# A change to a kernel

A Trainium2 kernel in raw Bass. Each change is traced through the code before it is run; then its result is given, and at the end why.

## The inputs

The reference program's inputs, by name, type and shape:

~~~text
x: float32 [1, 128, 128]
ctx_1024: float32 [1, 2048, 128]
mask_Bx1x1xS2_if1: int32 [1, 1, 1, 2048]
L0_xattn_w_sim: float32 [384]
L0_xattn_b_sim: float32 [1]
L0_xattn_W_qv: float32 [512, 128]
L0_xattn_b_qv: float32 [128]
L0_attn_Wq: float32 [128, 128]
L0_attn_bq: float32 [128]
L0_attn_Wk: float32 [128, 128]
L0_attn_bk: float32 [128]
L0_attn_Wv: float32 [128, 128]
L0_attn_bv: float32 [128]
L0_attn_Wo: float32 [128, 128]
L0_attn_bo: float32 [128]
L0_ffn_q_w: float32 [128, 128]
L0_ffn_q_b: float32 [128]
L0_ffn_k_w: float32 [128, 64]
L0_ffn_k_b: float32 [64]
L0_ffn_v_w: float32 [128, 64]
L0_ffn_v_b: float32 [64]
L0_ffn_o_w: float32 [128, 128]
L0_ffn_o_b: float32 [128]
L0_ffn_router_w: float32 [128, 8]
L0_ffn_router_b: float32 [8]
L0_ffn_w1: float32 [8, 128, 256]
L0_ffn_b1: float32 [8, 256]
L0_ffn_w2: float32 [8, 256, 128]
L0_ffn_b2: float32 [8, 128]
L1_xattn_Wq: float32 [128, 128]
L1_xattn_bq: float32 [128]
L1_xattn_Wk: float32 [128, 128]
L1_xattn_bk: float32 [128]
L1_xattn_Wv: float32 [128, 128]
L1_xattn_bv: float32 [128]
L1_xattn_Wo: float32 [128, 128]
L1_xattn_bo: float32 [128]
L1_attn_qkv_weight: float32 [384, 128]
L1_attn_proj_weight: float32 [128, 128]
L1_attn_proj_bias: float32 [128]
L1_ffn_q_nw: float32 [255, 128]
L1_ffn_q_nb: float32 [255]
L1_ffn_q_w1: float32 [256, 128, 16]
L1_ffn_q_b1: float32 [256, 16]
L1_ffn_q_w2: float32 [256, 16, 128]
L1_ffn_q_b2: float32 [256, 128]
L1_ffn_k_nw: float32 [255, 128]
L1_ffn_k_nb: float32 [255]
L1_ffn_k_w1: float32 [256, 128, 16]
L1_ffn_k_b1: float32 [256, 16]
L1_ffn_k_w2: float32 [256, 16, 128]
L1_ffn_k_b2: float32 [256, 128]
L1_ffn_v_nw: float32 [255, 128]
L1_ffn_v_nb: float32 [255]
L1_ffn_v_w1: float32 [256, 128, 16]
L1_ffn_v_b1: float32 [256, 16]
L1_ffn_v_w2: float32 [256, 16, 128]
L1_ffn_v_b2: float32 [256, 128]
L1_ffn_f_nw: float32 [255, 128]
L1_ffn_f_nb: float32 [255]
L1_ffn_f_w1: float32 [256, 128, 16]
L1_ffn_f_b1: float32 [256, 16]
L1_ffn_f_w2: float32 [256, 16, 128]
L1_ffn_f_b2: float32 [256, 128]
L2_xattn_W_q: float32 [128, 128]
L2_xattn_W_k: float32 [128, 128]
L2_xattn_W_v: float32 [128, 128]
L2_xattn_W_o: float32 [128, 128]
L2_xattn_b_o: float32 [128]
L2_attn_Wqkv: float32 [384, 128]
L2_attn_Wout: float32 [128, 128]
L2_attn_Wpos: float32 [16, 4]
L2_attn_coeffs: float32 [4, 101]
L2_ffn_ln1_scale: float32 [128]
L2_ffn_ln1_bias: float32 [128]
L2_ffn_w_qkv: float32 [128, 384]
L2_ffn_b_qkv: float32 [384]
L2_ffn_w_attnproj: float32 [128, 128]
L2_ffn_b_attnproj: float32 [128]
L2_ffn_ln2_scale: float32 [128]
L2_ffn_ln2_bias: float32 [128]
L2_ffn_w_gate: float32 [128, 8]
L2_ffn_b_gate: float32 [8]
L2_ffn_w_fc: float32 [8, 128, 512]
L2_ffn_b_fc: float32 [8, 512]
L2_ffn_w_fcproj: float32 [8, 512, 128]
L2_ffn_b_fcproj: float32 [8, 128]
L3_xattn_w_kv: float32 [128, 2048]
L3_xattn_w_q: float32 [128, 1024]
L3_xattn_w_out1: float32 [1024, 128]
L3_xattn_w_out2: float32 [128, 128]
L3_xattn_gamma: float32 [128]
L3_attn_Wq: float32 [128, 128]
L3_attn_Wk: float32 [128, 128]
L3_attn_Wv: float32 [128, 128]
L3_attn_Wm1: float32 [32, 128]
L3_attn_bm1: float32 [32]
L3_attn_Wm2: float32 [16, 32]
L3_attn_bm2: float32 [16]
L3_attn_Wproj: float32 [128, 128]
L3_attn_Wfc: float32 [512, 128]
L3_attn_Wcp: float32 [128, 512]
L3_ffn_conf_w: float32 [8, 128]
L3_ffn_conf_b: float32 [8]
L3_ffn_gate_w: float32 [8, 512, 128]
L3_ffn_up_w: float32 [8, 512, 128]
L3_ffn_down_w: float32 [8, 128, 512]
L3_ffn_wealth: float32 [8]
~~~

## The kernel

This version passes the check below. Parts that the changes do not touch are left out, as marked.

~~~python
from contextlib import ExitStack
import numpy as np
import concourse.bass as bass
from concourse import mybir
F32 = mybir.dt.float32
BF16 = mybir.dt.bfloat16
F32R = mybir.dt.float32r
I32 = mybir.dt.int32
ALU = mybir.AluOpType
ACT = mybir.ActivationFunctionType
AX = mybir.AxisListType
P = 128
CTX = 2048
KT_N = CTX // P
BANK = 512
NB = CTX // BANK
H = 16
# ... lines 18 to 35 left out
SHOWN = 105
# ... lines 37 to 75 left out
        self.sem, self.order, self.value, self.taken = sem, [], {}, 0
    def plan(self, *names):
        for n in names:
            assert n not in self.value, n
            self.order.append(n)
            self.value[n] = len(self.order)
    def at(self, name):
        return self.value[name]
    def now(self, name):
        assert self.order[self.taken] == name, (self.order[self.taken], name)
        self.taken += 1
        return 1
def build(nc, dram, out, scratch):
    ctx = ExitStack()
    with ctx:
# ... lines 91 to 94 left out
        ps = ctx.enter_context(nc.psum_tensor("banks", [P, 8, BANK], F32))
        tiles = {n: sb("p_" + n, [P, width(PACKS[n])]) for n in ("first", "const", "cols", "w_a")}
        rows_t = sb("p_rows", [P, width(ROWS)])
        REG = 8192
# ... lines 99 to 126 left out
        half = sb("half", [P, 2])
# ... lines 128 to 139 left out
        small = sb("small", [P, 64])
# ... lines 141 to 146 left out
        nmax = sb("nmax", [P, H])
# ... lines 148 to 157 left out
        rooted = sb("rooted", [P, 2])
# ... lines 159 to 162 left out
        at = {}
# ... lines 164 to 197 left out
        ctx_hi = over("ctx_hi", [P, CTX], region_at + 8 * REG + 4 * CTX)
        ctx_lo = over("ctx_lo", [P, CTX], region_at + 8 * REG + 8 * CTX)
# ... lines 200 to 206 left out
        T, V, A, G = (Steps(sem(n)) for n in ("tensor_steps", "vector_steps", "scalar_steps", "gpsimd_steps"))
# ... lines 208 to 211 left out
        v_link, a_link, g_link = sem("vector_link"), sem("scalar_link"), sem("gpsimd_link")
# ... lines 213 to 223 left out
        def vl(dve, ins):
            linked["v"] += 1
            ins.then_inc(v_link, 1)
            dve.wait_ge(v_link, linked["v"])
# ... lines 228 to 241 left out
        def mm(o, lhsT, rhs, start=True, stop=True):
            return nc.tensor.matmul(o, lhsT, rhs, start=start, stop=stop)
# ... lines 244 to 248 left out
        def stack_keys(sp, tag, high):
            sp.wait_ge(G.sem, G.at((tag, "low", 3)))
            for t in range(4):
                for part in range(3):
                    src = (high if part < 2 else keysT[:, :])[32 * t:32 * t + 32, :]
# ... lines 254 to 269 left out
        def _(sp):
# ... lines 271 to 315 left out
            sp.wait_ge(T.sem, T.at(("l3x", "pv", H // 2 - 1, 3)))
            load("w_l3f", region[:, 0:REG], dram["w_l3f"])
            sp.wait_ge(T.sem, T.at(("l3x", "w", H - 1)))
# ... lines 319 to 325 left out
        def table(i, func):
            nc.scalar.activation(table_at[:, i:i + 1], half[:, 0:1], func)
# ... lines 328 to 344 left out
        def norm_gpsimd(pool, tag):
            pool.wait_ge(V.sem, V.at(tag + ".var"))
            nc.gpsimd.tensor_tensor(mv[:, 3:4], mv[:, 2:3], half[:, 0:1], ALU.pow).then_inc(G.sem, G.now(tag + ".rstd"))
# ... lines 348 to 408 left out
        def self_tensor(pe, tag, first=None):
# ... lines 410 to 428 left out
            for half in range(2):
                for i, g in enumerate((half, 2 + half)):
                    taken(pe, tag, g)
                    for j in range(4):
                        v = 9 * (4 * g + j)
                        m = mm(ps[32 * j:32 * j + 32, 6 + half, i * P:(i + 1) * P], vaug[:, v:v + 32],
                               probsT[:, g, j * P:(j + 1) * P])
                m.then_inc(T.sem, T.now((tag, "U", half)))
            for bank, const, name in ((5, "places", ".sums"), (4, "place", ".fold")):
                for half in range(2):
                    steps = V if half else A
                    if bank == 5:
                        pe.wait_ge(steps.sem, steps.at((tag, "gathered", half)))
                    for i, g in enumerate((half, 2 + half)):
                        o = (2 * half + i) * P
                        m = mm(ps[:, bank, 0:P], at[const][:, 96 - 32 * g:224 - 32 * g], probs[:, 1, o:o + P],
                               half == i == 0, half == i == 1)
                m.then_inc(T.sem, T.now(tag + name))
            keep(10, 2)
        def self_vector(dve, tag):
            for g in range(4):
                dve.wait_ge(T.sem, T.at((tag, "s", g)))
                s = ps[:, g, :].rearrange("p (h t) -> p h t", h=4)
                m4 = nmax[:, 4 * g:4 * g + 4]
                m = nc.vector.tensor_reduce(m4, s, AX.X, ALU.max, negate=True)
# ... lines 454 to 469 left out
        def self_scalar(act, tag):
            for g in range(4):
                act.wait_ge(V.sem, V.at((tag, "sub", g)))
                if g % 2:
                    p = probs[:, 1, g * BANK:(g + 1) * BANK]
                    m = nc.scalar.activation(p, p, ACT.Exp)
                else:
                    for j in range(4):
                        h = 4 * g + j
                        m = nc.scalar.activation(probs[:, 1, h * P:(h + 1) * P], ps[:, g, j * P:(j + 1) * P], ACT.Exp,
                                                 bias=nmax[:, h:h + 1])
# ... lines 481 to 487 left out
        def queries_scalar(act, tag, which, scale=1.0):
# ... lines 489 to 500 left out
        def top2(dve, vals, mask):
# ... lines 502 to 506 left out
            vl(dve, nc.vector.tensor_tensor(small2[:, :], small2[:, :], at["before"], ALU.mult))
            vl(dve, nc.vector.tensor_tensor(small2[:, :], small2[:, :], small3[:, :], ALU.max))
            vl(dve, nc.vector.tensor_reduce(small3[:, 0:E], v3, AX.X, ALU.add))
# ... lines 510 to 525 left out
        def moe_tensor(pe, tag, w_in, w_gate, w_out, xT, per, between):
            ng = tag_groups[tag]
            def made(g, j):
                if w_gate is None:
                    pe.wait_ge(A.sem, A.at((tag, "a", g, j)))
                elif j in (0, 3):
# ... lines 532 to 578 left out
        def _(pool):
            nc.gpsimd.memset(one[:, :], 1.0).then_inc(G.sem, G.now("one"))
            nc.gpsimd.memset(half[:, 0:1], -0.5)
            nc.gpsimd.memset(half[:, 1:2], 0.5)
# ... lines 583 to 612 left out
        def l0x():
# ... lines 614 to 623 left out
            T.plan((tag, "t", 0), (tag, "t", 1), (tag, "pv", 0), "l0x.batt", (tag, "t", 2), (tag, "pv", 1), "l0x.bar",
                   (tag, "t", 3), (tag, "pv", 2), "l0x.y0", (tag, "pv", 3), "l0x.y")
# ... lines 626 to 631 left out
            def _(pe):
# ... lines 633 to 636 left out
                def turn(c):
                    pe.wait_ge(A.sem, A.at((tag, "x", c)))
                    if c >= 2:
                        evacuated(pe, c - 2)
                    for j in range(4):
                        m = tr(ps[:, 5 + c % 2, j * P:(j + 1) * P], probs[:, 0, (4 * c + j) * P:(4 * c + j + 1) * P])
                    m.then_inc(T.sem, T.now((tag, "t", c)))
                def weigh(c):
                    evacuated(pe, c)
                    if c == 0:
                        loaded(pe, "ctx")
                    for j in range(4):
                        t = 4 * c + j
                        m = mm(ps[:, 7, 0:P], values[:, t, 0:P], probsT[:, c, j * P:(j + 1) * P], t == 0, t == KT_N - 1)
                    m.then_inc(T.sem, T.now((tag, "pv", c)))
# ... lines 652 to 670 left out
                turn(0)
                turn(1)
                pe.wait_ge(V.sem, V.at("mask"))
                product(1, 0, xnT, True, False)
                weigh(0)
                pe.wait_ge(V.sem, V.at("l0x.row"))
                mm(batt, tC[0:1, :], one[0:1, 0:1]).then_inc(T.sem, T.now("l0x.batt"))
                turn(2)
                weigh(1)
                pe.wait_ge(V.sem, V.at("l0x.batt"))
                mm(bar, xn[:, :], s[:, 8:9]).then_inc(T.sem, T.now("l0x.bar"))
                turn(3)
                weigh(2)
                pe.wait_ge(V.sem, V.at("l0x.f"))
                product(1, 3, tF, False, True).then_inc(T.sem, T.now("l0x.y0"))
                weigh(3)
# ... lines 687 to 692 left out
            def _(dve):
# ... lines 694 to 704 left out
                nc.vector.tensor_reduce(masked_t[:, 16:17], masked_t[:, 0:16], AX.X, ALU.min).then_inc(
# ... lines 706 to 712 left out
                for b in QUARTERS:
                    dve.wait_ge(T.sem, T.at((tag, "s", b)))
                    m = nc.vector.tensor_reduce(small[:, b:b + 1], ps[:, b, :], AX.X, ALU.max)
                vl(dve, m)
                vl(dve, nc.vector.tensor_reduce(small[:, 4:5], small[:, 0:NB], AX.X, ALU.max))
                nc.vector.tensor_scalar(nmax[:, 0:1], small[:, 4:5], -1.0, None, ALU.mult).then_inc(V.sem, V.now("l0x.max"))
                nc.vector.tensor_tensor(s[:, 2:3], s[:, 1:2], small[:, 4:5], ALU.add).then_inc(V.sem, V.now("l0x.t"))
                dve.wait_ge(T.sem, T.at("l0x.row"))
                nc.vector.tensor_reduce(s[0:1, 4:5], row, AX.X, ALU.max, negate=True).then_inc(V.sem, V.now("l0x.rowmax"))
# ... lines 722 to 740 left out
                vl(dve, nc.vector.tensor_reduce(s[:, 11:12], wsum[:, :, 0], AX.X, ALU.add))
# ... lines 742 to 746 left out
                dve.wait_ge(T.sem, T.at((tag, "pv", 3)))
# ... lines 748 to 753 left out
            def _(act):
# ... lines 755 to 759 left out
                def weight(b):
                    nc.scalar.activation(probs[:, 0, b * BANK:(b + 1) * BANK], ps[:, b, :], ACT.Exp, bias=nmax[:, 0:1],
                                         accum_out=wsum[:, b, 0:1]).then_inc(A.sem, A.now((tag, "x", b)))
                weight(0)
                weight(1)
                act.wait_ge(V.sem, V.at("l0x.rowmax"))
                nc.scalar.activation(tC[0:1, :], row, ACT.Exp, bias=s[0:1, 4:5],
                                     accum_out=s[0:1, 5:6]).then_inc(A.sem, A.now("l0x.rowexp"))
                weight(2)
                weight(3)
# ... lines 770 to 773 left out
            def _(pool):
# ... lines 775 to 821 left out
                pool.wait_ge(T.sem, T.at((tag, "pv", 3)))
                nc.gpsimd.memset(values_t[:, 0:KT_N * VW].rearrange("p (u w) -> p u w", w=PW)[:, :, 16:18],
                                 1.0).then_inc(G.sem, G.now("pairs"))
        def l0a():
            tag = "l0a"
            late_plan(tag)
            T.plan("l0a.v", "l0a.qk", ("l1x", "kp", 0), ("l1x", "kp", 1))
            V.plan("l0a.v", "l0a.qk")
# ... lines 830 to 839 left out
            def _(pe):
# ... lines 841 to 847 left out
                mm(ps[:, 0, P:2 * P], xnT[:, :], at["w_l0a_k"]).then_inc(T.sem, T.now("l0a.qk"))
# ... lines 849 to 852 left out
                pe.wait_ge(V.sem, V.at("l0a.qk"))
# ... lines 854 to 864 left out
            def _(dve):
# ... lines 866 to 872 left out
                dve.wait_ge(T.sem, T.at("l0a.qk"))
# ... lines 874 to 884 left out
                nc.vector.tensor_tensor(rotated, rotated, swapped, ALU.add).then_inc(V.sem, V.now("l0a.qk"))
# ... lines 886 to 901 left out
        def l0f():
# ... lines 903 to 908 left out
            G.plan(*(("l1x", "low", b) for b in range(NB)))
# ... lines 910 to 951 left out
            def _(dve):
# ... lines 953 to 979 left out
                nc.vector.tensor_reduce(s[:, 9:10], s[:, 0:8], AX.X, ALU.add)
# ... lines 981 to 1011 left out
        def route_vector(dve, tag, bias):
# ... lines 1013 to 1015 left out
            vl(dve, nc.vector.tensor_reduce(s[:, 8:9], s[:, 56:64], AX.X, ALU.max))
# ... lines 1017 to 1054 left out
        def key_scalar(act, tag, b, bank, high, bias):
            act.wait_ge(T.sem, T.at((tag, "kp", b)))
            c = slice(b * BANK, (b + 1) * BANK)
            if bias is None:
                nc.scalar.copy(high[:, c].bitcast(F32R), ps[:, bank, :])
                m = nc.scalar.copy(keysT[:, c], ps[:, bank, :])
            else:
                nc.scalar.activation(high[:, c].bitcast(F32R), ps[:, bank, :], ACT.Identity, bias=bias)
                m = nc.scalar.activation(keysT[:, c], ps[:, bank, :], ACT.Identity, bias=bias)
            m.then_inc(A.sem, A.now((tag, "k", b)))
        def low_gpsimd(pool, tag, b, high):
            pool.wait_ge(A.sem, A.at((tag, "k", b)))
            c = slice(b * BANK, (b + 1) * BANK)
            nc.gpsimd.tensor_tensor(keysT[:, c], keysT[:, c], high[:, c], ALU.subtract).then_inc(
                G.sem, G.now((tag, "low", b)))
# ... lines 1070 to 1077 left out
        def cross(tag, before, w, scale, masked, q_bias, v_bias, o_bias, pack):
# ... lines 1079 to 1084 left out
            A.plan((tag, "high", 0), (tag, "high", 1))
# ... lines 1086 to 1093 left out
            if masked:
                G.plan((tag, "q", 1), ("l2x", "low", 0), (tag, "q", 2), ("l2x", "low", 1), (tag, "q", 3), ("l2x", "low", 2),
                       ("l2x", "low", 3))
# ... lines 1097 to 1115 left out
            hi = home[:, 3 * BANK:]
# ... lines 1117 to 1120 left out
            def score_bank(u):
                return 4 + u % 3 if u < final else (2, 3, 4, 5, 6)[(u - final) % 5]
            before_it = {u: max((v for v in range(u) if score_bank(v) == score_bank(u)), default=None) for u in range(last)}
# ... lines 1124 to 1131 left out
            def spread(engine, t):
                return engine.tensor_tensor(query_r[:, 4 * t * P:4 * (t + 1) * P].rearrange("p (h n) -> p h n", h=4),
                                            bc(hi[:, t * P:(t + 1) * P], 1, [P, 4, P]), bc(heads, 2, [P, 4, P]), ALU.mult)
            @on("pe")
            def _(pe):
# ... lines 1137 to 1155 left out
                def peak(k):
# ... lines 1157 to 1162 left out
                    if k in first:
# ... lines 1164 to 1170 left out
                        low, high = (keys[0:SHOWN, 0, b * BANK:(b + 1) * BANK] for b in (2 * a, 2 * a + 1))
                        q = query_r[0:SHOWN, h * P:(h + 1) * P]
                        mm(ps[:, 2 * i + 1, :], query_off[0:SHOWN, h * P:(h + 1) * P], low, True, False)
                        mm(ps[:, 2 * i + 1, :], q, high, False, True).then_inc(PD.sem, PD.now((tag, k)))
                        mm(ps[:, 2 * i, :], q, low).then_inc(PS.sem, PS.now((tag, h, a)))
# ... lines 1176 to 1184 left out
                def turn(q):
                    pe.wait_ge(GX.sem, GX.at((tag, q)))
                    if 0 < q < QUADS - 1:
                        pe.wait_ge(VM.sem, VM.at((tag, 4 * q + 4, 0)))
                    mm(turned(q), shifts[:, q % 2, :], ident).then_inc(PX.sem, PX.now((tag, q)))
                def score(u):
# ... lines 1191 to 1197 left out
                    mm(ps[:, score_bank(u), :], keys[0:SHOWN, q, t * P:(t + 1) * P],
                       query_r[0:SHOWN, 4 * q * P:4 * (q + 1) * P]).then_inc(PU.sem, PU.now((tag, u)))
                def weigh(u):
                    q, t = u // UNITS, u % UNITS
                    if t == 0 and q:
                        pe.wait_ge(VO.sem, VO.at((tag, q - 1)))
                    pe.wait_ge(AP_.sem, AP_.at((tag, u)))
                    for i in range(2):
                        j = 2 * (t % 2) + i
                        v = t * VW + (2 * q + i) * PW
                        o = u % HELD * BANK + 2 * i * P
                        m = mm(ps[32 * j:32 * j + 32, 7, 0:2 * P], values_t[:, v:v + 32], weighed[:, o:o + 2 * P],
                               t < 2, t >= KT_N - 2)
                    m.then_inc(PV.sem, PV.now((tag, u)))
# ... lines 1212 to 1249 left out
                turn(0)
# ... lines 1251 to 1258 left out
                for d in range(last // RUN - 2):
# ... lines 1260 to 1268 left out
                    for u in range(RUN * d, RUN * (d + 1)):
                        if u == RUN * d + RUN // 2 and c == 0 and q + 1 < QUADS:
                            turn(q + 1)
                        weigh(u)
                for half in range(2):
                    for u in range(last - RUN + 4 * half, last - RUN + 4 * half + 4):
                        score(u)
                    if half:
                        fold(QUADS - 2)
                    for u in range(last - 2 * RUN + 4 * half, last - 2 * RUN + 4 * half + 4):
                        weigh(u)
                for u in range(last - RUN, last):
                    weigh(u)
# ... lines 1282 to 1298 left out
            def _(dve):
                dve.wait_ge(V.sem, V.at(before))
                start_vector(dve, tag, o_bias, (lambda: distance_vector(dve, 3)) if masked else None)
                for i, group in enumerate(groups):
                    dve.wait_ge(A.sem, A.at((tag, "high", i)))
                    for t in group if masked else group[:1]:
                        low = hi[32:64, t * P:(t + 1 if masked else group[-1] + 1) * P]
                        o = ps[32:64, 5 if t else 4, t * P:(t + 1 if masked else group[-1] + 1) * P]
                        if masked:
                            m = nc.vector.scalar_tensor_tensor(low, o, q_bias[32:64, t:t + 1], low, ALU.add, ALU.subtract)
                        else:
                            m = nc.vector.tensor_tensor(low, o, low, ALU.subtract)
# ... lines 1311 to 1315 left out
                def peak(h, a):
# ... lines 1317 to 1325 left out
                    else:
                        nc.vector.tensor_reduce(peaks[:, h // 4 % 2, i:i + 1], ps[:, 2 * a:2 * a + 2, :], AX.XY, ALU.max,
# ... lines 1328 to 1369 left out
            def _(act):
                table(3 if masked else 4, ACT.Exp)
# ... lines 1372 to 1377 left out
                for i, group in enumerate(groups):
                    act.wait_ge(T.sem, T.at((tag, "product", i)))
                    for t in group if masked else group[:1]:
                        o = hi[0:96, t * P:(t + 1 if masked else group[-1] + 1) * P].bitcast(F32R)
# ... lines 1382 to 1385 left out
                    m.then_inc(A.sem, A.now((tag, "high", i)))
                if first:
                    act.wait_ge(V.sem, V.at((tag, "lowq", 0)))
                    act.wait_ge(G.sem, G.at(tag + ".row4"))
                    for h in range(4):
                        nc.scalar.activation(query_off[:, h * P:(h + 1) * P], hi[:, 0:P], ACT.Copy,
# ... lines 1392 to 1407 left out
                for u in range(last):
# ... lines 1409 to 1411 left out
                    nc.scalar.activation(weighed[:, u % HELD * BANK:(u % HELD + 1) * BANK], ps[:, score_bank(u), :], ACT.Exp,
                                         scale=seen[:, 0:1] if masked else scale).then_inc(AP_.sem, AP_.now((tag, u)))
            @on("pool")
            def _(pool):
                loaded(pool, "keys_" + tag)
                pool.wait_ge(G.sem, G.at(tag + ".row4") - 1)
                nc.gpsimd.memset(hi[96:128, :], 1.0 if masked else 0.0).then_inc(G.sem, G.now(tag + ".row4"))
# ... lines 1419 to 1491 left out
        def tree_plan(n, func=False):
# ... lines 1493 to 1497 left out
            if n in "qk":
# ... lines 1499 to 1504 left out
        def tree_gather_halves(pool, n, even, ready):
            i = TREES.index(n)
            rows = dram["tree1_" + n].rearrange("l (h c) -> (l h) c", h=2)
            for half, name in ((0, even), (1, ready)):
                pool.wait_ge(V.sem, V.at(name))
                at_row = leaf_no[:, 4 * (half + 1) + i:4 * (half + 1) + i + 1]
                nc.gpsimd.indirect_dma_start(leaves[n][0][:, half * HALF1:(half + 1) * HALF1], None, rows,
                                             bass.IndirectOffsetOnAxis(at_row, 0)).then_inc(
                    loads[f"leaf{half}_{n}"], 16)
# ... lines 1514 to 1534 left out
        def tree_tensor(pe, n):
# ... lines 1536 to 1539 left out
            if n in "qk":
# ... lines 1541 to 1546 left out
            elif n == "v":
# ... lines 1548 to 1596 left out
        def tree_chain(dve, n, base, between=None):
            h = units(n)
            for j in range(CHAIN):
# ... lines 1600 to 1611 left out
                elif j < CHAIN - 2:
# ... lines 1613 to 1616 left out
        def tree_scalar(act, n, first, last):
            h = units(n)
            if first == (PRODUCTS[n] * 4 if n in "qk" else SCALED[n]):
# ... lines 1620 to 1626 left out
            for j in range(first, last):
# ... lines 1628 to 1632 left out
                elif j % 4 == 3:
                    m.then_inc(A.sem, A.now(("p", n, j // 4)))
        def routes_columns(dve):
            p1, negw, lo, lw, l2w, first, last, away = (small2[:, k:k + 1] for k in range(8))
# ... lines 1637 to 1645 left out
            vl(dve, nc.vector.tensor_scalar(lo, away, negw, 2.0, ALU.mult, ALU.mult))
            vl(dve, nc.vector.tensor_tensor(lw, lo, negw, ALU.subtract))
            vl(dve, nc.vector.tensor_tensor(l2w, lw, negw, ALU.subtract))
        def routes_vector(dve, t):
            p1, negw, lo, lw, l2w = (small2[:, k:k + 1] for k in range(5))
            if t:
                vl(dve, nc.vector.tensor_scalar(lo, p1, 2.0, None, ALU.mult))
                nc.vector.tensor_scalar(lw, lo, 1.0, None, ALU.add)
                vl(dve, nc.vector.tensor_scalar(l2w, lo, 2.0, None, ALU.add))
            for c in range(2):
# ... lines 1656 to 1658 left out
                vl(dve, nc.vector.scalar_tensor_tensor(tD[:, :], leaf, lo, tD[:, :], ALU.is_ge, ALU.add))
# ... lines 1660 to 1684 left out
        def leaves_vector(dve, first, count, bank, name):
            at_leaf = leaf_at[:, first:first + count]
            vl(dve, nc.vector.tensor_reduce(at_leaf, ps[:, bank, 0:count * LEAVES].rearrange("p (n k) -> p n k", n=count),
                                            AX.X, ALU.max))
# ... lines 1689 to 1699 left out
        def l1f():
# ... lines 1701 to 1799 left out
            def _(dve):
# ... lines 1801 to 1823 left out
                for n in "qk":
# ... lines 1825 to 1827 left out
                def largest():
                    dve.wait_ge(T.sem, T.at("l1f.s"))
                    vl(dve, nc.vector.tensor_reduce(s[:, 0:1], ps[:, 0, 0:P], AX.X, ALU.max))
                    nc.vector.tensor_scalar(s[:, 1:2], s[:, 0:1], -1.0 / np.sqrt(float(P)), None,
                                            ALU.mult).then_inc(V.sem, V.now("l1f.m"))
                loaded(dve, "leaf2_v")
                tree_chain(dve, "v", tree_bias("v"), largest)
# ... lines 1835 to 1861 left out
            def _(act):
# ... lines 1863 to 1875 left out
                nc.scalar.activation(tF[:, :], ps[:, 0, 0:P], ACT.Exp, bias=s[:, 1:2], scale=float(1.0 / np.sqrt(P)),
# ... lines 1877 to 1888 left out
            def _(pool):
                pool.wait_ge(V.sem, V.at("l1f.var"))
                nc.gpsimd.tensor_tensor(roots[:, 0:2], mv[:, 2:4], half[:, 0:2], ALU.pow).then_inc(G.sem, G.now("l1f.rstd"))
                pool.wait_ge(V.sem, V.at("l1f.xx"))
                nc.gpsimd.tensor_tensor(roots[:, 3:4], roots[:, 2:3], half[:, 0:1], ALU.pow).then_inc(G.sem, G.now("l1f.xx"))
# ... lines 1894 to 1917 left out
        def l2a():
# ... lines 1919 to 1955 left out
            def _(pool):
                norm_gpsimd(pool, tag)
                pool.wait_ge(V.sem, V.at("l2a.xn"))
                gl(pool, nc.gpsimd.tensor_copy(ctx_hi[:, :], ctxT[:, :]))
                nc.gpsimd.tensor_tensor(ctx_lo[:, :], ctxT[:, :], ctx_hi[:, :].bitcast(F32),
                                        ALU.subtract).then_inc(G.sem, G.now("l3x.split"))
        def l2f():
# ... lines 1963 to 2023 left out
            def _(dve):
# ... lines 2025 to 2054 left out
                                               ALU.add).then_inc(V.sem, V.now("l2f2.h"))
                turn_vector(dve, "l2f2.h", xnT, 6)
                route_vector(dve, "l2f", at["l2f_gb"])
                dve.wait_ge(G.sem, G.at("l2f.rexp"))
                vl(dve, nc.vector.tensor_reduce(s[:, 9:10], s[:, 0:8], AX.X, ALU.add))
                vl(dve, nc.vector.reciprocal(s[:, 10:11], s[:, 9:10]))
                nc.vector.scalar_tensor_tensor(s[:, 32:40], s[:, 0:8], s[:, 10:11], s[:, 24:32], ALU.mult,
                                               ALU.mult).then_inc(V.sem, V.now("l2f.mask"))
                dve.wait_ge(T.sem, T.at("l2f.rank"))
                vl(dve, nc.vector.tensor_copy(s[:, 40:48], ps[:, 7, 0:E]))
                loaded(dve, "l2f_b2")
                for e in range(E):
                    nc.vector.tensor_scalar(perm[:, e * P:(e + 1) * P], at["iota1"], s[:, 40 + e:41 + e],
                                            s[:, 32 + e:33 + e], ALU.is_equal,
                                            ALU.mult).then_inc(V.sem, V.now(("l2f.perm", e)))
                for e in range(E):
                    dve.wait_ge(T.sem, T.at((tag, "o", (3, 3, 3, 3, 5, 5, 6, 7)[e])))
                    nc.vector.tensor_tensor(probs[:, 0, e * P:(e + 1) * P], expert(tag, e), b2rows[:, e * P:(e + 1) * P],
                                            ALU.add).then_inc(V.sem, V.now(("l2f.eo", e)))
                end_vector(dve, tag, ps[:, 6, 0:P], xb[:, :], "l2f.y")
            @on("act")
            def _(act):
                queries_scalar(act, tag, 2, float(8 ** -0.5))
                self_scalar(act, tag)
                table(1, ACT.Gelu_apprx_tanh)
                moe_scalar(act, tag, ACT.Gelu_apprx_tanh, at["l2f_bfc"])
            @on("pool")
            def _(pool):
                pool.wait_ge(V.sem, V.at("l2f.var"))
                nc.gpsimd.tensor_tensor(roots[:, 0:2], mv[:, 2:4], half[:, 0:1].broadcast_to([P, 2]), ALU.pow).then_inc(
                    G.sem, G.now("l2f.rstd"))
                norm_gpsimd(pool, "l2f2")
                route_gpsimd(pool, "l2f")
                loaded(pool, "ctx2")
                pool.wait_ge(V.sem, V.at("l2f.mask"))
                gl(pool, nc.gpsimd.tensor_copy(rows_hi[:, :], values_t[:, 0:CTX]))
                pool.wait_ge(V.sem, V.at(("l2f.perm", E - 1)))
                nc.gpsimd.tensor_tensor(rows_lo[:, :], values_t[:, 0:CTX], rows_hi[:, :].bitcast(F32),
                                        ALU.subtract).then_inc(G.sem, G.now("l3x.rows"))
        def l3x():
            tag = "l3x"
            late_plan(tag)
            T.plan(("l3x.qk", 0))
# ... lines 2098 to 2107 stand in the diff
                T.plan((tag, "t", g, 0), (tag, "t", g, 1))
                if g % 2 == 0 and g >= 4:
                    T.plan((tag, "w", g - 4), (tag, "w", g - 3))
                if more:
# ... lines 2112 to 2142 stand in the diff
                    V.plan((tag, "u", g // 2 - 1))
                V.plan((tag, "e", g, 2), (tag, "e", g, 3))
                if g % 2 and g >= 3 and more:
                    V.plan((tag, "u", g // 2 - 1))
            T.plan((tag, "pv", H // 2 - 1, 2), (tag, "pv", H // 2 - 1, 3),
                   (tag, "w", H - 2), (tag, "w", H - 1))
            V.plan((tag, "a", H - 4), (tag, "a", H - 3), (tag, "u", H // 2 - 1), (tag, "a", H - 2), (tag, "a", H - 1))
            turn_plan("l3x.1")
            T.plan("l3x.2")
            V.plan("l3xo.var")
# ... lines 2153 to 2159 stand in the diff
            def sides(g, c, of):
                return of[:, 4 * c:4 * c + 4, g % 2, :]
            def queries(k, i):
# ... lines 2163 to 2169 stand in the diff
                        m = mm(ps[:, homes[k][i], (c % 4) * P:(c % 4 + 1) * P], folded(2 * c + i), xnT[:, :])
                m.then_inc(T.sem, T.now(("l3x.qk", name)))
            def high(k, i):
                return nc.scalar.copy(of_group(query_r[:, :], k, i), queries(k, i))
            def rest(k, i):
                return nc.vector.tensor_tensor(of_group(query_lo[:, :], k, i), queries(k, i),
                                               of_group(query_r[:, :].bitcast(F32), k, i), ALU.subtract)
            @on("pe")
            def _(pe):
                keep(9, 0)
                pe.wait_ge(A.sem, A.at("l3x.folded"))
                late_tensor(pe, tag, "l2f.x")
                keep(7, 0)
                pe.wait_ge(V.sem, V.at("l3x.x0.T"))
                against_context(0, (0, 1), 0)
                keep(9, 0)
                pe.wait_ge(A.sem, A.at(("l3x.qhi", 0)))
                pe.wait_ge(G.sem, G.at("l3x.split"))
                loaded(pe, "ctx2")
# ... lines 2189 to 2218 stand in the diff
                        pe.wait_ge(V.sem, V.at((tag, "a", 2 * p - 3)))
                    o = ps[:, 6 + p % 2, 0:2 * P]
                    for c in cs:
                        pe.wait_ge(V.sem, V.at((tag, "e", 2 * p + 1, c)))
                        for t in range(4 * c, 4 * c + 4):
                            hi, lo = (of[:, t, :, :].rearrange("p a b -> p (a b)") for of in (weights_hi, weights_lo))
                            rhi, rlo = rows_hi[:, t * P:(t + 1) * P], rows_lo[:, t * P:(t + 1) * P]
                            mm(o, rhi, hi, t == 0, False)
                            mm(o, rhi, lo, False, False)
                            m = mm(o, rlo, hi, False, t == KT_N - 1)
                        m.then_inc(T.sem, T.now((tag, "pv", p, c)))
                def output(p):
                    pe.wait_ge(V.sem, V.at((tag, "u", p)))
                    for i in range(2):
                        h = 2 * p + i
                        mm(ps[:, 6 + p % 2, (2 + i) * P:(3 + i) * P], pair[:, i * P:(i + 1) * P],
                           w_vo[:, h * P:(h + 1) * P]).then_inc(T.sem, T.now((tag, "w", h)))
# ... lines 2236 to 2244 stand in the diff
                    turn(g, 1)
                    if g % 2 == 0 and g >= 4:
                        output(g // 2 - 2)
                    if g + 1 < H:
# ... lines 2249 to 2264 stand in the diff
                keep(8, 0)
                output(H // 2 - 1)
                keep(18, 0)
                turn_tensor(pe, "l3x.1", tF[:, :], (tag, "a", H - 1), 4)
                keep(6, 0)
                pe.wait_ge(V.sem, V.at("l3x.1.T"))
                mm(ps[:, 5, 0:P], tB[:, :], at["w_b.l3x_o2"]).then_inc(T.sem, T.now("l3x.2"))
            @on("dve")
            def _(dve):
                dve.wait_ge(V.sem, V.at("l2f.x"))
                late_vector(dve, tag, None)
                for i in range(2):
                    dve.wait_ge(A.sem, A.at(("l3x.qhi", i)))
                    rest(0, i).then_inc(V.sem, V.now(("l3x.qlo", i)))
                dve.wait_ge(G.sem, G.at("l3x.rstd"))
                nc.vector.tensor_scalar(rooted[:, 0:1], mv[:, 3:4], 0.125, None, ALU.mult)
                nc.vector.tensor_scalar(rooted[:, 1:2], mv[:, 3:4], -0.125, None, ALU.mult).then_inc(
                    V.sem, V.now("l3x.rooted"))
# ... lines 2283 to 2292 stand in the diff
                    nc.vector.tensor_tensor(sides(g, c, weights_lo), turned(g, c).rearrange("p (a b) -> p a b", a=4),
                                            sides(g, c, weights_hi).bitcast(F32), ALU.subtract).then_inc(
                                                V.sem, V.now((tag, "e", g, c)))
                def take(p):
                    dve.wait_ge(T.sem, T.at((tag, "pv", p, 3)))
                    nc.vector.tensor_copy(pair, ps[:, 6 + p % 2, 0:2 * P]).then_inc(V.sem, V.now((tag, "u", p)))
                def add(p):
                    two = slice(2 * p, 2 * p + 2)
                    vl(dve, nc.vector.tensor_tensor(small3[:, two], wsum[:, 0, two], wsum[:, 1, two], ALU.add))
                    vl(dve, nc.vector.reciprocal(small2[:, two], small3[:, two]))
                    for i in range(2):
                        g = 2 * p + i
                        dve.wait_ge(T.sem, T.at((tag, "w", 2 * p + 1)))
                        o = ps[:, 6 + p % 2, (2 + i) * P:(3 + i) * P]
                        if g:
                            dve.wait_ge(V.sem, V.at((tag, "a", g - 1)))
                            m = nc.vector.scalar_tensor_tensor(tF[:, :], o, small2[:, g:g + 1], tF[:, :], ALU.mult, ALU.add)
                        else:
                            m = nc.vector.tensor_scalar(tF[:, :], o, small2[:, g:g + 1], None, ALU.mult)
# ... lines 2312 to 2330 stand in the diff
                        take(g // 2 - 1)
                    low(g, 2)
                    low(g, 3)
                    if g % 2 and g >= 3 and g + 1 < H:
                        take(g // 2 - 1)
                add(H // 2 - 2)
                take(H // 2 - 1)
                add(H // 2 - 1)
                dve.wait_ge(T.sem, T.at("l3x.1.turned"))
                nc.vector.tensor_scalar(tB[:, :], ps[:, 4, 0:P], 0.0, None, ALU.max).then_inc(V.sem, V.now("l3x.1.T"))
                dve.wait_ge(T.sem, T.at("l3x.2"))
                scaled_norm(dve, "l3xo", ps[:, 5, 0:P], at["l3x_g"])
                dve.wait_ge(G.sem, G.at("l3xo.rstd"))
                nc.vector.scalar_tensor_tensor(xs[:, 1 - x_at[tag], :], xn[:, :], mv[:, 3:4], xs[:, x_at[tag], :], ALU.mult,
                                               ALU.add).then_inc(
                    V.sem, V.now("l3x.x"))
            @on("act")
            def _(act):
                table(2, ACT.Exp)
                act.wait_ge(T.sem, T.at(("l3x.qk", 0)))
                for i in range(2):
                    high(0, i).then_inc(A.sem, A.now(("l3x.qhi", i)))
                def weight(g, half):
                    if half == 0:
                        act.wait_ge(V.sem, V.at((tag, "m", g)))
# ... lines 2356 to 2363 stand in the diff
                    act.wait_ge(T.sem, T.at((tag, "t", g, c)))
                    if g >= 2:
                        act.wait_ge(T.sem, T.at((tag, "pv", g // 2 - 1, c)))
                    nc.scalar.copy(sides(g, c, weights_hi), turned(g, c).rearrange(
# ... lines 2368 to 2377 stand in the diff
                        weight(g + 1, 0)
# ... lines 2379 to 2385 stand in the diff
                            weight(g + 1, 0)
                            weight(g + 1, 1)
                    else:
                        weight(g + 1, 0)
# ... lines 2390 to 2398 stand in the diff
                loaded(pool, "w_c")
                pool.wait_ge(V.sem, V.at("l3x.x0.T"))
                for name, dst in (("k", keysT[:, 0:8 * P]), ("q", shared[:, 8 * P:])):
                    nc.gpsimd.tensor_copy(dst.rearrange("p (a b) -> p a b", b=8), bc(at["w_c." + name], 2, [P, P, 8]))
                for h in range(H):
                    m = nc.gpsimd.tensor_copy(
                        keysT[:, 8 * P + 64 * h:8 * P + 64 * h + 64].rearrange("p (a b) -> p a b", a=8),
                        bc(at["w_c.v"][:, 8 * h:8 * h + 8], 1, [P, 8, 8]))
                m.then_inc(G.sem, G.now("l3a.wide"))
                norm_gpsimd(pool, "l3xo")
        def l3a():
            tag = "l3a"
            V.plan("l3a.var", "l3a.xn")
            turn_plan("l3a.xn")
            T.plan("l3a.m1")
            V.plan("l3a.m1", "l3a.nb")
            T.plan(("l3a.k", 0), "l3a.z", ("l3a.v", 0), ("l3a.q", 0), ("l3a.s", 0), ("l3a.s", 1), ("l3a.k", 1),
                   ("l3a.v", 1), ("l3a.q", 1))
            A.plan("l3a.z", ("l3a.k", 0), ("l3a.d", 0), ("l3a.d", 1), ("l3a.q", 0), ("l3a.k", 1), ("l3a.q", 1),
                   ("l3a.fc", 0), ("l3a.fc", 1))
            V.plan("l3a.s", ("l3a.st", 0), ("l3a.st", 1))
            T.plan("l3a.y")
            V.plan("l3a.y")
            T.plan("l3a.pT", "l3a.p")
            V.plan("l3a.pT")
            T.plan(("l3a.fc", 0), ("l3a.fc", 1))
            V.plan(("l3a.fc", 0), ("l3a.fc", 1))
            T.plan("l3a.cp")
            V.plan("l3a.x")
            s = small4
            n8 = 8 * P
            kx, qx, st8, dx = (probs[:, 0, 0:n8], probs[:, 0, n8:], probs[:, 1, 0:n8], probs[:, 1, n8:])
            ux = sbq[:, 0:n8]
            wide_k, wide_v, wide_q = keysT[:, 0:n8], keysT[:, n8:], shared[:, n8:]
            G.plan("l3a.rstd", "l3a.sel")
            @on("pe")
            def _(pe):
                keep(40, 0)
                pe.wait_ge(V.sem, V.at("l3x.x"))
                keep(18, 0)
                pe.wait_ge(V.sem, V.at("l3a.var"))
                keep(11, 0)
# ... lines 2441 to 2532 left out
            def _(act):
                act.wait_ge(T.sem, T.at("l3a.z"))
                act.wait_ge(V.sem, V.at("l3a.nb"))
                nc.scalar.activation(tB[0:H, :], ps[0:H, 7, 0:P], ACT.Exp, bias=s[0:H, 0:1],
# ... lines 2537 to 2558 left out
        def l3f():
# ... lines 2560 to 2583 left out
            def _(dve):
# ... lines 2585 to 2592 left out
                nc.vector.tensor_reduce(s[:, 40:41], s[:, 16:24], AX.X, ALU.max, negate=True).then_inc(V.sem, V.now("l3f.bm"))
# ... lines 2594 to 2613 left out
            def _(act):
                act.wait_ge(V.sem, V.at("l3f.conf"))
                nc.scalar.activation(s[:, 8:16], s[:, 0:8], ACT.Exp, scale=-1.0).then_inc(A.sem, A.now("l3f.conf"))
                act.wait_ge(V.sem, V.at("l3f.bm"))
                nc.scalar.activation(s[:, 0:8], s[:, 16:24], ACT.Exp, bias=s[:, 40:41]).then_inc(A.sem, A.now("l3f.w"))
# ... lines 2619 to 2689 left out
    c["before"] = np.tile((e[None, :] < e[:, None]).reshape(1, E * E), (P, 1))
# ... lines 2691 to 2720 left out
        return np.ascontiguousarray(np.concatenate(got, axis=1))
# ... lines 2722 to 2786 left out
~~~

## The check

Each version is built for the chip and then run in the instruction-level simulator with its race detector on. The run must end, and the outputs must be finite and agree with the reference within bounds. A version can fail by a data race, a semaphore race, a deadlock, NaN or inf, wrong values, a read of memory that it has not written, or a refusal by the build. The simulator fills memory that was never written with NaN and refuses most reads of bytes that still belong to an earlier tile. The race detector takes semaphore waits and drains, with what follows from them, as order. Queue order serves between TensorE's matmuls and transposes, except in the row-tile case below; on another engine it does not order a compute instruction's write after an earlier compute instruction's read, whatever the distance. It also counts as data races, when nothing orders them, two engines on one PSUM bank and 32-partition quadrant, reads included; two matmuls from different row tiles of one tiling mode into one bank and quadrant; and two Pool instructions in which different Q7 cores both read or both write the same 16 partitions, the cores being counted from each operand's start partition. A wait on an engine's compute instruction covers its earlier compute instructions. Most reads of SBUF or PSUM bytes last written under another tensor's name are refused, padding included.

## Change 1, to the kernel above

~~~diff
--- before.py
+++ after.py
@@ -2098,10 +2098,17 @@
             V.plan(("l3x.qlo", 0), ("l3x.qlo", 1), "l3x.rooted")
             A.plan(("l3x.qhi", 0), ("l3x.qhi", 1))
             G.plan("l3a.wide")
-            T.plan((tag, "s", 0, 0), (tag, "s", 0, 1), ("l3x.qk", 1))
-            V.plan((tag, "m", 0), ("l3x.qlo", 2))
-            A.plan((tag, "x", 0, 0), (tag, "x", 0, 1), ("l3x.qhi", 2))
-            for g in range(H):
+            T.plan((tag, "s", 0, 0), (tag, "s", 0, 1), (tag, "s", 1, 0), (tag, "s", 1, 1), (tag, "t", 0, 0), (tag, "t", 0, 1),
+                   ("l3x.qk", 1), (tag, "t", 0, 2), (tag, "t", 0, 3), (tag, "t", 1, 0), (tag, "t", 1, 1),
+                   (tag, "s", 2, 1), (tag, "s", 2, 0), (tag, "t", 1, 2), (tag, "t", 1, 3), (tag, "pv", 0, 0), (tag, "pv", 0, 1),
+                   ("l3x.qk", 2))
+            A.plan((tag, "x", 0, 0), (tag, "x", 0, 1), (tag, "e", 0, 0), (tag, "e", 0, 1), (tag, "x", 1, 0), ("l3x.qhi", 2),
+                   (tag, "e", 0, 2), (tag, "e", 0, 3), (tag, "x", 1, 1), (tag, "e", 1, 0), (tag, "e", 1, 1),
+                   (tag, "e", 1, 2), (tag, "e", 1, 3), (tag, "x", 2, 0), (tag, "x", 2, 1), ("l3x.qhi", 3))
+            V.plan((tag, "m", 0), (tag, "m", 1), (tag, "e", 0, 0), (tag, "e", 0, 1), ("l3x.qlo", 2),
+                   (tag, "e", 0, 2), (tag, "e", 0, 3), (tag, "e", 1, 0), (tag, "e", 1, 1), (tag, "m", 2),
+                   (tag, "e", 1, 2), (tag, "e", 1, 3))
+            for g in range(2, H):
                 more = g + 1 < H
                 if more:
                     T.plan((tag, "s", g + 1, 0))
@@ -2112,31 +2119,29 @@
                     T.plan((tag, "s", g + 1, 1))
                 else:
                     T.plan((tag, "w", H - 4), (tag, "w", H - 3))
-                if g == 0:
-                    T.plan(("l3x.qk", 2))
                 T.plan((tag, "t", g, 2), (tag, "t", g, 3))
                 if g % 2:
                     T.plan((tag, "pv", g // 2, 0), (tag, "pv", g // 2, 1))
                 elif g:
                     T.plan((tag, "pv", g // 2 - 1, 2), (tag, "pv", g // 2 - 1, 3))
-                if g == 1:
+                if g == 2:
                     T.plan(("l3x.qk", 3))
                 A.plan((tag, "e", g, 0), (tag, "e", g, 1))
                 if g == H - 2:
                     A.plan((tag, "x", g + 1, 0), (tag, "x", g + 1, 1), (tag, "e", g, 2), (tag, "e", g, 3))
-                elif g % 2 or g == 0:
+                elif g % 2:
                     A.plan((tag, "e", g, 2), (tag, "e", g, 3))
                     if more:
                         A.plan((tag, "x", g + 1, 0), (tag, "x", g + 1, 1))
                 else:
                     A.plan((tag, "x", g + 1, 0), (tag, "e", g, 2), (tag, "e", g, 3), (tag, "x", g + 1, 1))
-                if g < 2:
-                    A.plan(("l3x.qhi", 3 + g))
+                if g == 2:
+                    A.plan(("l3x.qhi", 4))
                 V.plan((tag, "e", g, 0), (tag, "e", g, 1))
                 if more:
                     V.plan((tag, "m", g + 1))
-                if g in (1, 2):
-                    V.plan(("l3x.qlo", 2 + g))
+                if g in (2, 3):
+                    V.plan(("l3x.qlo", 1 + g))
                 if g % 2 == 0 and g >= 4:
                     V.plan((tag, "a", g - 4), (tag, "a", g - 3))
                 if g == H - 2:
@@ -2153,7 +2158,7 @@
             G.plan("l3xo.rstd")
             V.plan("l3x.x")
             groups = ((0, 1), (1, 4), (4, 8))
-            homes = ((1, 2), (6, 7), (7, 7))
+            homes = ((1, 2), (2, 3), (7, 7))
             def of_group(ap, k, i):
                 return ap.rearrange("p (c s q) -> p c s q", s=2, q=P)[:, groups[k][0]:groups[k][1], i, :]
             pair = shared[:, 0:2 * P]
@@ -2163,7 +2168,9 @@
                 a, b = groups[k]
                 return ps[:, homes[k][i], (a % 4) * P:((b - 1) % 4 + 1) * P].rearrange("p (c q) -> p c q", q=P)
             def turned(g, c):
-                return ps[:, c if g == H - 1 else 4 + c % 2, :]
+                return ps[:, c if g == H - 1 else (4 if g else 0) + c % 2, :]
+            def score_bank(h, b):
+                return 4 * (h == 1) + b
             def against_context(k, sides_of, name):
                 for c in range(*groups[k]):
                     for i in sides_of:
@@ -2189,30 +2196,31 @@
                 def score(h, b):
                     hi, lo = query_r[:, h * P:(h + 1) * P], query_lo[:, h * P:(h + 1) * P]
                     c = slice(b * BANK, (b + 1) * BANK)
-                    mm(ps[:, b, :], hi, ctx_hi[:, c], True, False)
-                    mm(ps[:, b, :], hi, ctx_lo[:, c], False, False)
+                    o = ps[:, score_bank(h, b), :]
+                    mm(o, hi, ctx_hi[:, c], True, False)
+                    mm(o, hi, ctx_lo[:, c], False, False)
                     if h == b == 0:
                         pe.wait_ge(V.sem, V.at(("l3x.qlo", 0)))
-                    return mm(ps[:, b, :], lo, ctx_hi[:, c], False, True)
+                    return mm(o, lo, ctx_hi[:, c], False, True)
                 def scores(h, half):
-                    if h:
+                    if h > 2:
                         pe.wait_ge(A.sem, A.at((tag, "x", h - 1, half)))
-                    if h == 2 and half == 0:
-                        pe.wait_ge(V.sem, V.at(("l3x.qlo", 2)))
+                    if h == 2:
+                        pe.wait_ge(V.sem, V.at(("l3x.qlo", 2) if half else (tag, "e", 0, 3)))
                     for b in (2 * half, 2 * half + 1):
                         m = score(h, b)
                     m.then_inc(T.sem, T.now((tag, "s", h, half)))
                 def turn(g, c):
                     pe.wait_ge(A.sem, A.at((tag, "x", g, c // 2)))
                     n = 4 * g + c - 2
-                    if n >= 0 and g < H - 1:
+                    if g == 0 and c >= 2:
+                        pe.wait_ge(V.sem, V.at((tag, "e", 0, c - 2)))
+                    if n >= 4 and g < H - 1:
                         pe.wait_ge(V.sem, V.at((tag, "e", n // 4, n % 4)))
                     for j in range(4):
                         m = tr(turned(g, c)[:, j * P:(j + 1) * P], probs[:, g % 2, (4 * c + j) * P:(4 * c + j + 1) * P])
                     m.then_inc(T.sem, T.now((tag, "t", g, c)))
                 def weigh(p, cs):
-                    if p == 0 and 0 in cs:
-                        pe.wait_ge(V.sem, V.at(("l3x.qlo", 2)))
                     if p == 1 and 0 in cs:
                         pe.wait_ge(V.sem, V.at(("l3x.qlo", 4)))
                     if p >= 2 and 0 in cs:
@@ -2236,9 +2244,24 @@
                 scores(0, 0)
                 pe.wait_ge(V.sem, V.at(("l3x.qlo", 1)))
                 scores(0, 1)
+                scores(1, 0)
+                scores(1, 1)
+                turn(0, 0)
+                turn(0, 1)
+                pe.wait_ge(A.sem, A.at((tag, "x", 0, 1)))
                 against_context(1, (0, 1), 1)
                 pe.wait_ge(G.sem, G.at("l3x.rows"))
-                for g in range(H):
+                turn(0, 2)
+                turn(0, 3)
+                turn(1, 0)
+                turn(1, 1)
+                scores(2, 1)
+                scores(2, 0)
+                turn(1, 2)
+                turn(1, 3)
+                weigh(0, (0, 1))
+                against_context(2, (0,), 2)
+                for g in range(2, H):
                     if g + 1 < H:
                         scores(g + 1, 0)
                     turn(g, 0)
@@ -2249,16 +2272,13 @@
                         scores(g + 1, 1)
                     else:
                         output(H // 2 - 2)
-                    if g == 0:
-                        pe.wait_ge(V.sem, V.at(("l3x.qlo", 2)))
-                        against_context(2, (0,), 2)
                     turn(g, 2)
                     turn(g, 3)
                     if g % 2:
                         weigh(g // 2, (0, 1))
                     elif g:
                         weigh(g // 2 - 1, (2, 3))
-                    if g == 1:
+                    if g == 2:
                         pe.wait_ge(V.sem, V.at(("l3x.qlo", 3)))
                         against_context(2, (1,), 3)
                 weigh(H // 2 - 1, (2, 3))
@@ -2283,10 +2303,13 @@
                 dve.wait_ge(V.sem, V.at("l3x.rooted"))
                 def largest(h, half):
                     dve.wait_ge(T.sem, T.at((tag, "s", h, half)))
-                    return nc.vector.tensor_reduce(small[:, half:half + 1], ps[:, 2 * half:2 * half + 2, :], AX.XY, ALU.max)
-                def shift(h):
-                    vl(dve, largest(h, 1))
-                    nc.vector.tensor_scalar(nmax[:, h:h + 1], small[:, 0:1], small[:, 1:2], rooted[:, 1:2], ALU.max,
+                    b = score_bank(h, 2 * half)
+                    o = 2 * (h % 2) + half
+                    return nc.vector.tensor_reduce(small[:, o:o + 1], ps[:, b:b + 2, :], AX.XY, ALU.max)
+                def shift(h, half=1):
+                    o = 2 * (h % 2)
+                    vl(dve, largest(h, half))
+                    nc.vector.tensor_scalar(nmax[:, h:h + 1], small[:, o:o + 1], small[:, o + 1:o + 2], rooted[:, 1:2], ALU.max,
                                             ALU.mult).then_inc(V.sem, V.now((tag, "m", h)))
                 def low(g, c):
                     dve.wait_ge(A.sem, A.at((tag, "e", g, c)))
@@ -2312,19 +2335,31 @@
                         m.then_inc(V.sem, V.now((tag, "a", g)))
                 largest(0, 0)
                 shift(0)
+                largest(1, 0)
+                shift(1)
+                low(0, 0)
+                low(0, 1)
                 dve.wait_ge(A.sem, A.at(("l3x.qhi", 2)))
                 rest(1, 0)
                 rest(1, 1).then_inc(V.sem, V.now(("l3x.qlo", 2)))
-                for g in range(H):
+                low(0, 2)
+                low(0, 3)
+                largest(2, 1)
+                low(1, 0)
+                low(1, 1)
+                shift(2, 0)
+                low(1, 2)
+                low(1, 3)
+                for g in range(2, H):
                     if g + 1 < H:
                         largest(g + 1, 0)
                     low(g, 0)
                     low(g, 1)
                     if g + 1 < H:
                         shift(g + 1)
-                    if g in (1, 2):
-                        dve.wait_ge(A.sem, A.at(("l3x.qhi", 2 + g)))
-                        rest(2, g - 1).then_inc(V.sem, V.now(("l3x.qlo", 2 + g)))
+                    if g in (2, 3):
+                        dve.wait_ge(A.sem, A.at(("l3x.qhi", 1 + g)))
+                        rest(2, g - 2).then_inc(V.sem, V.now(("l3x.qlo", 1 + g)))
                     if g % 2 == 0 and g >= 4:
                         add(g // 2 - 2)
                     if g == H - 2:
@@ -2356,8 +2391,9 @@
                         if g >= 2:
                             act.wait_ge(T.sem, T.at((tag, "t", g - 2, 3)))
                     o = half * 2 * BANK
+                    b = score_bank(g, 2 * half)
                     nc.scalar.activation(probs[:, g % 2, o:o + 2 * BANK],
-                                         ps[:, 2 * half:2 * half + 2, :].rearrange("p a b -> p (a b)"), ACT.Exp,
+                                         ps[:, b:b + 2, :].rearrange("p a b -> p (a b)"), ACT.Exp,
                                          bias=nmax[:, g:g + 1], scale=rooted[:, 0:1],
                                          accum_out=wsum[:, half, g:g + 1]).then_inc(A.sem, A.now((tag, "x", g, half)))
                 def evict(g, c):
@@ -2368,10 +2404,22 @@
                         "p (a b) -> p a b", a=4)).then_inc(A.sem, A.now((tag, "e", g, c)))
                 weight(0, 0)
                 weight(0, 1)
+                evict(0, 0)
+                evict(0, 1)
+                weight(1, 0)
                 act.wait_ge(T.sem, T.at(("l3x.qk", 1)))
                 high(1, 0)
                 high(1, 1).then_inc(A.sem, A.now(("l3x.qhi", 2)))
-                for g in range(H):
+                evict(0, 2)
+                evict(0, 3)
+                weight(1, 1)
+                for c in range(4):
+                    evict(1, c)
+                weight(2, 0)
+                weight(2, 1)
+                act.wait_ge(T.sem, T.at(("l3x.qk", 2)))
+                high(2, 0).then_inc(A.sem, A.now(("l3x.qhi", 3)))
+                for g in range(2, H):
                     evict(g, 0)
                     evict(g, 1)
                     if g == H - 2:
@@ -2379,7 +2427,7 @@
                         weight(g + 1, 1)
                         evict(g, 2)
                         evict(g, 3)
-                    elif g % 2 or g == 0:
+                    elif g % 2:
                         evict(g, 2)
                         evict(g, 3)
                         if g + 1 < H:
@@ -2390,9 +2438,9 @@
                         evict(g, 2)
                         evict(g, 3)
                         weight(g + 1, 1)
-                    if g < 2:
-                        act.wait_ge(T.sem, T.at(("l3x.qk", 2 + g)))
-                        high(2, g).then_inc(A.sem, A.now(("l3x.qhi", 3 + g)))
+                    if g == 2:
+                        act.wait_ge(T.sem, T.at(("l3x.qk", 3)))
+                        high(2, 1).then_inc(A.sem, A.now(("l3x.qhi", 4)))
             @on("pool")
             def _(pool):
                 norm_gpsimd(pool, tag)
~~~

### Trace

1. The diff, in order.
 - Plans: T, A and V get explicit lists for heads 0 to 2, and the loop starts at g=2. qk 3 and qhi 4 move to g=2; qlo 3 and 4 move to g=2 and 3.
 - `homes[1]` goes from banks (6,7) to (2,3).
 - `turned(0,c)` uses banks 0/1. `score_bank` puts head 1 in banks 4-7.
 - PE: waits in `scores`, `turn` and `weigh` change, and there is a new prologue.
 - DVE: `small` column is 2*(h%2)+half, `shift` takes a half, and there is a new prologue.
 - ACT: `weight` uses `score_bank`, with a new prologue and one `high` at g=2.

2. Does T's code match its plan?
 - Prologue: s00, s01, s10, s11, t00, t01, qk1, t02, t03, t10, t11, s21, s20, t12, t13, pv00, pv01, qk2. This equals the list.
 - g=2: s30, t20, t21, s31, t22, t23, pv02, pv03, qk3. Equal.
 - The later trips and g=15 keep their shape.

3. A and V against their plans.
 - A: x00, x01, e00, e01, x10, qhi2, e02, e03, x11, e10..e13, x20, x21, qhi3. At g=2: e20, e21, x30, e22, e23, x31, qhi4. Both match.
 - V: m0, m1, e00, e01, qlo2, e02, e03, e10, e11, m2, e12, e13. At g=2: e20, e21, m3, qlo3, e22, e23. qlo4 comes at g=3 through `1 + g`. It matches, so no `now` assertion fires.

4. Is the first use of banks 4-7 by `scores(1, *)` safe, now that it has no x wait? The queue has already waited for `("l3x.qlo", 1)`, which covers every earlier counted DVE instruction, and that one waited for qhi 1, which covers earlier ACT work. Head 1's query halves are group 0, i=1, written by the same pair. Banks 0-3 with the head 0 scores are disjoint. Closed.

5. Turned tiles of head 0.
 - `turn(0,0)` and `turn(0,1)` write banks 0 and 1 after x00, which followed m0, so both readers are done.
 - `turn(0,2)` and `turn(0,3)` wait for `(tag, "e", 0, c - 2)` on V, that is e00 and e01. Each V value followed ACT's copy of the same bank.
 - ACT's e01 on bank 1 runs beside DVE's low(0,0) on bank 0, which are different banks.

6. Context group 1 in banks 2/3. PE waits for `A.at((tag, "x", 0, 1))` first, so scores 0 are consumed there. ACT's `high` and DVE's `rest` read them, and qlo 2 follows both. `scores(2,1)` waits for qlo 2 before writing banks 2/3. `scores(2,0)` waits for V e03, the last reader of banks 0/1. Group 1 holds heads 2 to 7, so qlo 2 also supplies the operands of head 2.

7. Head 1's turns, banks 4/5.
 - c=0,1 wait for x10; n is 2 and 3, below 4, so there is no e wait, and none is needed, because the bank's last readers are m1's reductions and x10.
 - c=2,3 give n=4,5 and wait for e10 and e11. g=2, c=0 gives n=6, e12.
 - Bank 6 for `weigh(0, (0, 1))`: `turn(1,2)` waited for x11, which read 6/7. The same wait frees bank 7 for `against_context(2, (0,), 2)`. The removed qlo 2 wait guarded the old home in bank 6 and is no longer needed.
 - Bank 7 again: qlo 3 is waited for before qk 3, and `weigh(1, ...)` waits for qlo 4.

8. WAR on `small`, where DVE queue order does not serve.
 - `largest(2,1)` overwrites column 1, read by shift(0). It waits for T s21, PE waited for qlo 2, and that covers m0.
 - `largest(2,0)` on column 0 follows s20, behind e03, also after m0.
 - `largest(3,0)` on column 2 waits for s30, after x20, after m2, after m1.
 - Head 4 on column 0 follows s40, x30, m3. Closed at every parity.
 - In `shift(2, 0)` the scalar operands are column 0 from the linked reduction and column 1 from an earlier one, which the link wait covers.

9. SBUF reuse.
 - x20 writes `probs[:, 0]` after T t03. x30 waits for t13.
 - e20 writes weights side 0 after pv00. e22 waits for pv02, issued after t23, which needs only V e21. There is no cycle.

10. Does starting turns before `G.at("l3x.rows")` expose anything? ACT and DVE now write the weights before PE's rows wait. If those weights share bytes with the pool's sources, a race could follow. DVE, however, waited for `G.at("l3x.rstd")` before `rooted`, and the pool issues that rstd after l2f's rows instruction. A wait on it covers the rows. m0, x00 and t00 descend from it. `weigh` itself comes after PE's explicit rows wait.
 The layouts of `folded`, `weights_hi` and `weights_lo` are in omitted lines. e00 and x10 now precede qk 1, while before they followed it; an overlap with `folded` cannot be judged here. Earlier, e00 preceded qk 2 and qk 3, and x10 preceded qk 3, so those parts of `folded` were already live beside these writes.

11. Deadlock walk.
 - m1 needs s11, which needs nothing more. x10 needs m1.
 - PE's qk 1 needs x01, then qhi 2 needs qk 1 and x10, and qlo 2 needs qhi 2.
 - PE's turn(0,2) needs e00, issued by DVE after m1. s21 needs qlo 2; s20 needs e03, which needs t02/t03, both earlier on PE.
 - DVE's `largest(2,1)` stands before low(1,0), and s21 does not need e10.
 - t12 needs e10 and x11, while ACT's x11 needs m1 only. x20 needs m2, which needs s20.
 - g=2: s30 needs x20, and s31 needs x21. DVE's m3 then leads to qlo 3, whose qhi 3 needs qk 2, already issued. PE waits for qlo 3 after s31.
 - g=3: qlo 4 needs m4 (s41, needing x31) and qhi 4 (qk 3, already issued). `weigh(1, (0,1))` comes after s41. No cycle.

12. ACT against DVE on PSUM. x10 on 4/5 is beside low(0,*) on 0/1. x11 on 6/7 is beside `largest(2,1)` on 2/3. `rest(1,*)` on 2/3 is beside e02/e03 on 0/1. e12 on bank 4 follows t12, after V e10. x20 on 0/1 is beside low(1,2) on 4. `high(2,0)` on 7 is beside `largest(3,*)` on 0-3. The Trainium skill's PSUM page makes bank × quadrant the collision unit, even for two reads, and each pair differs in bank.

13. Operand legality: `ps[:, b:b + 2, :]` with b=4 or 6 stays in the eight banks, the scalar operands remain [P,1] fp32, and head 8, the first of group 2, is needed only at g=7, long after qlo 3 and 4.

14. Weighing: plans match, banks hand over through named waits, and no cycle was found. The riskiest new access is `scores(2, 0)` overwriting banks 0/1 of head 0's turned tiles, closed by `(tag, "e", 0, 3)`. What remains is only the unseen overlays. The forecast is a pass.

Verdict before the run: it passes the check (chance of passing: 86 in 100).

### Result

The version passed the check.

## Why change 1 passed

A near version failed with a data race:

~~~text
RaceCondition: Single-core race (core 0)
WRITE(small) without proper synchronization with prior op READ(small) which is DVE instruction #564, but this WRITE is only synchronized with DVE instructions through #563.
Prior Instruction I-4847 : DVE TensorScalarPtr wait:S[vector_link]>=140 out=[dt.float32@nmax_set:[[16, 128], [1, 1]]] in=[dt.float32@small_set:[[64, 128], [1, 1]], dt.float32@small_set+1:[[64, 128], [1, 1]], dt.float32@rooted_set+1:[[2, 128], [1, 1]]] op0=AluOpType.max reverse0=False op1=AluOpType.mult reverse1=False apply_transpose=False is_tensor_scalar_addr=False is_scalar_tensor_tensor=False is_tensor_tensor_scan=False negate_second_output=False  update:S[vector_steps]++1
[cut]
~~~

From that version to this one:

~~~diff
--- before.py
+++ after.py
@@ -2305,8 +2305,10 @@
                     dve.wait_ge(T.sem, T.at((tag, "s", h, half)))
                     b = score_bank(h, 2 * half)
-                    return nc.vector.tensor_reduce(small[:, half:half + 1], ps[:, b:b + 2, :], AX.XY, ALU.max)
+                    o = 2 * (h % 2) + half
+                    return nc.vector.tensor_reduce(small[:, o:o + 1], ps[:, b:b + 2, :], AX.XY, ALU.max)
                 def shift(h, half=1):
+                    o = 2 * (h % 2)
                     vl(dve, largest(h, half))
-                    nc.vector.tensor_scalar(nmax[:, h:h + 1], small[:, 0:1], small[:, 1:2], rooted[:, 1:2], ALU.max,
+                    nc.vector.tensor_scalar(nmax[:, h:h + 1], small[:, o:o + 1], small[:, o + 1:o + 2], rooted[:, 1:2], ALU.max,
                                             ALU.mult).then_inc(V.sem, V.now((tag, "m", h)))
                 def low(g, c):
~~~

The easiest place to break is DVE's scratch tile `small`. The check states the deciding rule: queue order on DVE does not order a write after an earlier read.

In the starting kernel `scores(1, 0)` waited for `(tag, "x", 0, 0)`. `weight(0, 0)` had waited for `(tag, "m", 0)`, so `largest(1, 0)` came after the read in `shift(0)`. The change narrows that wait to `if h > 2:`, so the wait of `largest(1, 0)` on `(tag, "s", 1, 0)` no longer covers m0.

The near version still wrote `small[:, half:half + 1]`. Its message names a TensorScalarPtr that reads `small_set` and `small_set+1` and writes `nmax_set` without offset, which is m0, instruction #564. The later write was synchronized only through #563. The message does not print the writer; it is likely `largest(1, 0)`, the next write of column 0.

`o = 2 * (h % 2) + half` sends head 1 to columns 2 and 3. Columns 0 and 1 are next rewritten by head 2: `largest(2, 1)` follows s21, behind `("l3x.qlo", 2)`, and `largest(2, 0)` follows s20, behind `(tag, "e", 0, 3)`. Both V values come after m0. `largest(3, 0)` on column 2 follows s30, then x20, m2 and so m1.

What the near version's race would do on a chip: not run.

The trace in hindsight. The forecast was right. Step 8 decided it, with the correct waits for heads 2, 3 and 4. It never treated head 1, whose scores lost the x wait and which the new columns protect, and step 14 ranked `scores(2, 0)` as riskiest instead.

Step 8 is false in "the scalar operands are column 0": column 0 is the tensor input, and the scalars are column 1 and `rooted[:, 1:2]`. Step 9 is false in "which needs only V e21": `turn(2, 3)` also waits for A x21, which adds no cycle. Step 11 is false in "ACT's x11 needs m1 only": on ACT's queue `weight(1, 1)` also stands behind the waits for qk 1, t02 and t03, all earlier on PE than t12, so no cycle follows.

Step 10 left the overlap with `folded` open because its layout is in left-out lines. The pass settles it for the simulator only.

To carry over. When a wait is removed so that a producer can run ahead, list the scratch columns its consumers rewrite, and find a wait that still covers the last read of each, starting with the first iteration that lost the wait.
